# A change to a kernel

A Trainium2 kernel in raw Bass. Each change is traced through the code before it is run; then its result is given, and at the end why.

## The inputs

From the reference program:

~~~python
kernel_name = 'mk_adaln_d4_jaxref_r8_7a2975'
~~~

The reference program's inputs, by name, type and shape:

~~~text
L0_attn_x: float32 [8, 256, 128]
L0_attn_W_qkv: float32 [128, 384]
L0_attn_b_qkv: float32 [384]
L0_attn_W_out: float32 [128, 128]
L0_attn_b_out: float32 [128]
L0_ffn_norm1_w: float32 [128]
L0_ffn_norm2_w: float32 [128]
L0_ffn_Wq: float32 [128, 128]
L0_ffn_Wdkv: float32 [64, 128]
L0_ffn_Wuk: float32 [128, 64]
L0_ffn_Wuv: float32 [128, 64]
L0_ffn_Wo: float32 [128, 128]
L0_ffn_ln_g: float32 [64]
L0_ffn_ln_b: float32 [64]
L0_ffn_gate_w: float32 [4, 128]
L0_ffn_gate_b: float32 [4]
L0_ffn_W1: float32 [4, 512, 128]
L0_ffn_b1: float32 [4, 512]
L0_ffn_W2: float32 [4, 128, 512]
L0_ffn_b2: float32 [4, 128]
L0_c: float32 [8, 128]
L0_wmod: float32 [128, 768]
L1_attn_Wq: float32 [128, 128]
L1_attn_bq: float32 [128]
L1_attn_Wk: float32 [128, 128]
L1_attn_bk: float32 [128]
L1_attn_Wv: float32 [128, 128]
L1_attn_bv: float32 [128]
L1_attn_Wo: float32 [128, 128]
L1_attn_bo: float32 [128]
L1_attn_entropy_ema: float32 [16]
L1_attn_entropy_threshold: float32 [16]
L1_ffn_router_w: float32 [32, 128]
L1_ffn_router_bias: float32 [32]
L1_ffn_gate_w: float32 [32, 128, 128]
L1_ffn_up_w: float32 [32, 128, 128]
L1_ffn_down_w: float32 [32, 128, 128]
L1_ffn_sgate_w: float32 [512, 128]
L1_ffn_sup_w: float32 [512, 128]
L1_ffn_sdown_w: float32 [128, 512]
L1_c: float32 [8, 128]
L1_wmod: float32 [128, 768]
L2_attn_wq: float32 [128, 128]
L2_attn_bq: float32 [128]
L2_attn_wk: float32 [128, 128]
L2_attn_bk: float32 [128]
L2_attn_wv: float32 [128, 128]
L2_attn_bv: float32 [128]
L2_attn_wo: float32 [128, 128]
L2_attn_bo: float32 [128]
L2_ffn_proj: float32 [128, 16]
L2_ffn_C1: float32 [16, 64]
L2_ffn_Win1: float32 [129, 64]
L2_ffn_Wout1: float32 [512, 64]
L2_ffn_C2: float32 [16, 64]
L2_ffn_Win2: float32 [513, 64]
L2_ffn_Wout2: float32 [128, 64]
L2_c: float32 [8, 128]
L2_wmod: float32 [128, 768]
L3_attn_ln_gamma: float32 [128]
L3_attn_ln_beta: float32 [128]
L3_attn_w_qkv: float32 [128, 3072]
L3_attn_w_out: float32 [1024, 128]
L3_ffn_gate_w: float32 [1, 128, 8]
L3_ffn_experts: float32 [8, 128, 128]
L3_c: float32 [8, 128]
L3_wmod: float32 [128, 768]
~~~

## The kernel

This version passes the check below. Parts that the changes do not touch are left out, as marked.

~~~python
import numpy as np
from contextlib import ExitStack
import concourse.bass as bass
from concourse import mybir
F32 = mybir.dt.float32
BF16 = mybir.dt.bfloat16
F16 = mybir.dt.float16
I32 = mybir.dt.int32
U32 = mybir.dt.uint32
ALU = mybir.AluOpType
ACT = mybir.ActivationFunctionType
AX = mybir.AxisListType
P = 128
B, S, D = 8, 256, 128
T = S // P
H = 16
HD = D // H
# ... lines 18 to 53 left out
QUICK_STEPS = 3
# ... lines 55 to 81 left out
CONSTS = [("ident", P),
# ... lines 83 to 90 left out
    def __init__(self, sem, per, passes=PASSES, before=0):
        self.sem, self.per = sem, per
        self.base = {}
        total = before
        for ph in PHASES:
# ... lines 96 to 134 left out
    def __init__(self, sem, per, first=0):
        self.sem, self.per, self.first = sem, per, first
    def __call__(self, m, n):
        return (m - self.first) * self.per + n
def adaln_program(nc, x_in, c_in, const_in, ali_in, weights_in, out):
    ctx = ExitStack()
    with ctx:
# ... lines 142 to 157 left out
        def C(name, rows=P):
            at, n = consts_at[name]
            return const[0:rows, at:at + n]
        places = {ph: offsets(COLUMNS[ph]) for ph in WEIGHED}
        region = [sb(f"weights{i}", [P, max(places[ph][1] for ph in WEIGHED[i::2])]) for i in range(2)]
        def W(ph, name, rows=P):
# ... lines 164 to 168 left out
        identb = sb("identb", [P, P], BF16)
# ... lines 170 to 221 left out
        width = sb("width", [P, 1])
# ... lines 223 to 265 left out
        earlier, ones_b = parts[:, 2, 0:P], parts[:, 2, P:2 * P]
# ... lines 267 to 319 left out
        ps = ctx.enter_context(nc.psum_tensor("bank", [P, 8, 512], F32))
        pb = [ps[:, i, :] for i in range(8)]
# ... lines 322 to 444 left out
        pv_done = signal("pv_done", **pairs)
        out_psum = signal("out_psum", l1_attn=1, l2_ffn=1, l3_attn=1, l3_out=1)
        silu_spread, mod_psum, mod_taken, pad_clear, link_dve, link_pool = map(
            once, ("silu_spread", "mod_psum", "mod_taken", "pad_clear", "link_dve", "link_pool"))
# ... lines 449 to 505 left out
        mid_ready = signal("mid_ready", l1_attn=QUICK_STEPS)
# ... lines 507 to 528 left out
        def tiles(flat):
            return flat.rearrange("p (t n) -> p t n", t=T)
        def both(row):
            return row.unsqueeze(1).to_broadcast([P, T, row.shape[1]])
        def now(b):
            return 0 <= b < B
# ... lines 535 to 697 left out
        def _(pool):
            nc.gpsimd.memset(identb[:], 0.0).then_inc(masks_ready, 1)
# ... lines 700 to 713 left out
            nc.gpsimd.affine_select(out=identb[:], in_=identb[:], compare_op=ALU.not_equal, fill=1.0, base=0,
# ... lines 715 to 728 left out
            def l3_scale(h, ph="l3_attn"):
                if h % 2 == 0:
                    pool.wait_ge(rinv_ready.sem, rinv_ready(ph, 0, h // 2 + 1))
                row = tiles(probs3[h % PROBS3])
# ... lines 733 to 819 left out
            def piped(ph):
# ... lines 821 to 843 left out
                for m, there in iterations(ph):
# ... lines 845 to 875 left out
                    if m == 2 * B and ph == "l0_attn":
                        for half_in_place in stack_in:
                            pool.wait_ge(half_in_place.sem, half_in_place(m, 0))
                        split_l1(0)
# ... lines 880 to 887 left out
            def split_l1(b, ph="l1_attn"):
                part_of = lambda r: pair(slice(0, P), r, r)
                pool.wait_ge(qkv_ready.sem, qkv_ready(ph, b, 1))
                for half_in_place in stacked:
                    pool.wait_ge(half_in_place.sem, half_in_place(ph, b, 0))
                link(nc.gpsimd.tensor_copy(part_of(0), compact))
                link(nc.gpsimd.tensor_tensor(rest, compact, part_of(0), ALU.subtract))
                link(nc.gpsimd.tensor_copy(part_of(1), rest))
                nc.gpsimd.tensor_tensor(part_of(2), rest, part_of(1), ALU.subtract).then_inc(parts_ready.sem, 1)
                pool.wait_ge(parts_ready.sem, parts_ready(ph, b, 1))
# ... lines 898 to 929 left out
                step = guesses[b % 3][:, 1, :]
                pool.wait_ge(start_ready.sem, start_ready(ph, b, 1))
                first = tried_first[b % 2][:, 0, :]
                link(nc.gpsimd.tensor_tensor(start_step[:], first, step, ALU.mult))
                link(nc.gpsimd.tensor_tensor(first_gain, start_step[:], per_count, ALU.mult))
                link(nc.gpsimd.tensor_tensor(first_base, first_gain, aim_below, ALU.mult))
                nc.gpsimd.tensor_tensor(first_base, first_base, first, ALU.add).then_inc(ends_ready.sem, 1)
                pool.wait_ge(ends_ready.sem, ends_ready(ph, b, 1))
            def first_ends(b, ph="l1_attn"):
                at = b % 2
                pool.wait_ge(mid_ready.sem, mid_ready(ph, b, 1))
                first, below = tried_first[at][:, 0, :], tried_first[at][:, 1, :]
                link(nc.gpsimd.tensor_tensor(over[at][:, 0, :], first_side, start_step[:], ALU.mult))
                link(nc.gpsimd.tensor_tensor(over[at][:, 0, :], over[at][:, 0, :], first, ALU.add))
                link(nc.gpsimd.tensor_tensor(under[at][:, 0, :], over[at][:, 0, :], start_step[:], ALU.subtract))
                link(nc.gpsimd.tensor_tensor(under[at][:, 1, :], below, under_below, ALU.subtract))
                link(nc.gpsimd.tensor_tensor(under[at][:, 1, :], under[at][:, 1, :], first_side, ALU.mult))
                link(nc.gpsimd.tensor_tensor(under[at][:, 1, :], under[at][:, 1, :], under_below, ALU.add))
                link(nc.gpsimd.tensor_tensor(over[at][:, 1, :], over_below, below, ALU.subtract))
                link(nc.gpsimd.tensor_tensor(over[at][:, 1, :], over[at][:, 1, :], first_side, ALU.mult))
                nc.gpsimd.tensor_tensor(over[at][:, 1, :], over[at][:, 1, :], below, ALU.add).then_inc(ends_ready.sem, 1)
                pool.wait_ge(ends_ready.sem, ends_ready(ph, b, 2))
            def candidates(b, g, ph="l1_attn"):
                if g < CANDS:
                    pool.wait_ge(kept_ready.sem, kept_ready(ph, b, g // 2 + 1))
                if b or g >= CANDS:
                    used = b * GROUPS + g - CANDS
                    pool.wait_ge(marked_ready.sem, marked_ready(ph, used // GROUPS, used % GROUPS + 1))
                for two in (slice(0, 2), slice(2, 4)):
                    last = nc.gpsimd.tensor_tensor(cands[g % CANDS][:, two, :], group_of(b, g)[:, two, :], at_most(b, g)[:, two, :], ALU.mult)
                last.then_inc(cand_ready.sem, 1)
            def add_out(b, ph="l1_attn"):
                pool.wait_ge(out_taken.sem, out_taken(ph, b, 1))
                link(nc.gpsimd.tensor_tensor(sum_b[:], sum_b[:], both(gates1[:, b * D:(b + 1) * D]), ALU.mult))
                row = x[:, b * T:(b + 1) * T, :]
                nc.gpsimd.tensor_tensor(row, row, sum_b[:], ALU.add).then_inc(pass_done.sem, 1)
            def gather_tiles(i, ph="l1_ffn"):
                if i >= RING1:
                    pool.wait_ge(wide_turned.sem, wide_turned(ph, 0, 2 * PAIRS + i - RING1 + 1))
                for t in range(PER_GROUP):
                    at = PER_GROUP * i + t
                    nc.gpsimd.indirect_dma_start(gathered[i % RING1][:, t, :], None, h_rows,
                                                 bass.IndirectOffsetOnAxis(ap=token_of[:, at:at + 1], axis=0)).then_inc(gather_in[i % RING1], 16)
            def bring_back(b, halves_of=(0, 1), ph="l1_ffn"):
                if b >= RING1 and 0 in halves_of:
                    pool.wait_ge(gather_in[b % RING1], 16 * PER_GROUP * (GROUPS1 // RING1) + 16 * T * TOP1 * (b // RING1))
                for i in [TOP1 * (T * b + t) + i for t in halves_of for i in range(TOP1)]:
                    nc.gpsimd.indirect_dma_start(brought[:, i, :], None, y_rows,
                                                 bass.IndirectOffsetOnAxis(ap=row_index[:, i:i + 1], axis=0)).then_inc(gather_in[b % RING1], 16)
            def l1_ffn(ph="l1_ffn"):
                nc.gpsimd.iota(slot_numbers, [[1, P]], 0, 0, allow_small_or_imprecise_dtypes=True).then_inc(pair_ready.sem, 1)
                nc.gpsimd.iota(tile_numbers, [[P, TILES1]], 0, 0, allow_small_or_imprecise_dtypes=True).then_inc(pair_ready.sem, 1)
                nc.gpsimd.iota(lane, [[1, 1]], 1, 1, allow_small_or_imprecise_dtypes=True)
                nc.gpsimd.iota(token_numbers, [[4 * P, PAIRS], [1, 4]], 1, 4, allow_small_or_imprecise_dtypes=True).then_inc(pair_ready.sem, 1)
                nc.gpsimd.iota(tile_limits, [[P, 16]], 0, 0, allow_small_or_imprecise_dtypes=True).then_inc(pair_ready.sem, 1)
                wide_root(ph, 2)
                for s in range(SHARED1):
                    pool.wait_ge(silu_g.sem, silu_g(ph, 0, s + 1))
                    if s >= 2:
                        pool.wait_ge(expert_psum.sem, expert_psum(ph, 0, s - 1))
                    nc.gpsimd.tensor_tensor(shared_hid[s % 2], shared_silu[s % 2], up_copy[s % 2], ALU.mult).then_inc(hid_ready.sem, 1)
                pool.wait_ge(h_stored, 16 * PAIRS)
                pool.wait_ge(asked.sem, asked(ph, 0, 10))
                for i in range(GROUPS1):
                    gather_tiles(i)
            def l1_attn(ph="l1_attn"):
                split_l1(1)
                ask_start(0)
                for n in range(-1, B):
                    if now(n + 3):
                        front_root(n + 3)
                    if now(n):
                        for g in range(2, CANDS):
                            candidates(n, g)
                    if now(n + 1):
                        start_ends(n + 1)
                    if now(n):
                        pool.wait_ge(over_ready.sem, over_ready(ph, n, 1))
                    if now(n + 1):
                        first_ends(n + 1)
                    if now(n):
                        for g in range(CANDS, CANDS + 2):
                            candidates(n, g)
                    if now(n - 1):
                        add_out(n - 1)
                    if now(n + 3):
                        split_l1(n + 3)
                    if now(n):
                        for g in range(CANDS + 2, GROUPS):
                            candidates(n, g)
                    if now(n + 2):
                        pool.wait_ge(mid_ready.sem, mid_ready(ph, n + 1, 2))
                        guess(n + 2)
                    if now(n + 1):
                        for g in range(2):
                            candidates(n + 1, g)
                    if now(n + 2):
                        ask_start(n + 2)
                wide_root("l1_ffn", 0)
                wide_root("l1_ffn", 1)
                add_out(B - 1)
            for ph in WEIGHED:
                if ph in RUNS:
                    piped(ph)
                if ph == "l1_attn":
                    l1_attn()
                    continue
                if ph in PIPED:
                    continue
                if ph == "l3_attn":
                    l3_attn()
                    continue
                if ph == "l1_ffn":
                    l1_ffn()
                    continue
                if ph == "l2_ffn":
                    wide_root(ph, 2)
                if ph == "l3_ffn":
                    pool.wait_ge(routes_ready, 1)
                    nc.gpsimd.partition_all_reduce(colmax[:], routes[:].rearrange("p t b e -> p (t b e)"), P,
                                                   bass.bass_isa.ReduceOp.max).then_inc(sink_max, 1)
        @block.tensor
        def _(pe):
            mm = nc.tensor.matmul
            def wide_front(ph, logits):
                layer = PHASES.index(ph) // 2
                for j in range(2):
                    last = mm(pb[0][:, j * B:(j + 1) * B], W(ph, "wmod")[:, j * D:(j + 1) * D],
                              silu_c[:, layer * B:(layer + 1) * B], start=True, stop=True)
                last.then_inc(wide_mod.sem, 1)
                def turn(u):
                    pe.wait_ge(wide_ready.sem, wide_ready(ph, 0, 1 if u < PAIRS - 1 else 3))
                    for i in range(4):
                        last = nc.tensor.transpose(pb[2 + u][:, i * P:(i + 1) * P], normed_of(ph)[:, 4 * u + i, :], C("ident"))
                    last.then_inc(wide_turned.sem, 1)
                def logits_of(u):
                    n = W(ph, logits).shape[1]
                    pe.wait_ge(wide_feat.sem, wide_feat(ph, 0, u + 1))
                    for j in range(4 * u, 4 * u + 4):
                        last = mm(pb[0 if ph == "l2_ffn" and u >= 2 else 1][:, j * n:(j + 1) * n], feats[:, j // T, j % T * P:(j % T + 1) * P], W(ph, logits),
                                  start=True, stop=True)
                    if u == PAIRS - 1 or (ph == "l2_ffn" and u == 1):
                        last.then_inc(wide_logits.sem, 1)
                for u in range(PAIRS - 1):
                    turn(u)
                pe.wait_ge(wide_silu.sem, wide_silu(ph, 0, 1))
                for b in range(B):
                    last = mm(pb[6 + b // 4][:, b % 4 * D:(b % 4 + 1) * D], silu_8[:, b, :], W(ph, "wmod")[:, 2 * D:3 * D],
                              start=True, stop=True)
                last.then_inc(wide_mod.sem, 1)
                for u in range(PAIRS - 1):
                    logits_of(u)
                turn(PAIRS - 1)
                logits_of(PAIRS - 1)
            def mod_piped(ph):
                pe.wait_ge(pass_done.sem, pass_done(ph, 0, 1))
                layer = PHASES.index(ph) // 2
                for j in range(2):
                    last = mm(pb[6][:, j * B:(j + 1) * B], W(ph, "wmod")[:, j * D:(j + 1) * D],
                              silu_c[:, layer * B:(layer + 1) * B], start=True, stop=True)
                last.then_inc(mod_psum, 1)
                pe.wait_ge(silu_spread, 1 + 2 * (ph == "l2_attn"))
                spread_mod(ph, 2, scored)
            def spread_mod(ph, j, to):
                for b in range(B):
                    last = mm(to[:, b * D:(b + 1) * D], silu_n[:, b, :], W(ph, "wmod")[:, j * D:(j + 1) * D], start=True, stop=True)
                last.then_inc(mod_psum, 1)
            def scale_of_ffn(ph="l0_ffn"):
                pe.wait_ge(loaded[1], 3 * 16)
                pe.wait_ge(mod_taken, 2)
                spread_mod(ph, 1, scored)
            def mod_ffn(ph="l0_ffn"):
                spread_mod(ph, 0, turned_scores)
                spread_mod(ph, 2, ps[:, 4:6, :].rearrange("p c n -> p (c n)"))
                nc.tensor.transpose(pb[7][:, 0:P], W(ph, "n1"), C("ident"))
                nc.tensor.transpose(pb[7][:, P:2 * P], W(ph, "n2"), C("ident"))
                nc.tensor.transpose(pb[7][0:64, 2 * P:3 * P], W(ph, "lng"), C("ident"))
                nc.tensor.transpose(pb[7][0:64, 3 * P:4 * P], W(ph, "lnb"), C("ident")).then_inc(mod_psum, 1)
            def mask_diagonal(diagonal, hidden, n):
                w, groups = MASK_WIDTH, P // MASK_WIDTH
                for i in range(HPG):
                    for g in range(groups):
                        at, r = slice(w * g, w * g + w), (g + groups // HPG * i) % groups
                        of = slice(w * r, w * r + w)
                        last = mm(diagonal[at, i, :, at], identb[of, of], hidden[of, of].unsqueeze(1).to_broadcast([w, 1024 // n // HPG, w]),
# ... lines 1115 to 1172 left out
            def turn_max(m, u):
# ... lines 1174 to 1193 left out
                for t in range(T):
                    last = mm(bank[0:rows, t * P:(t + 1) * P], nmax_parts[u][:, t * rows:(t + 1) * rows], identb[:], start=True, stop=True)
                last.then_inc(nmax_psum.sem, 1)
            def turn_normed(m):
# ... lines 1198 to 1203 left out
                for t in range(T):
                    last = nc.tensor.transpose(pb[6][:, t * P:(t + 1) * P], xb[:, t, :], C("ident"))
# ... lines 1206 to 1220 left out
            def turn_latent(m):
# ... lines 1222 to 1224 left out
                for t in range(T):
                    last = nc.tensor.transpose(pb[6][0:64, t * P:(t + 1) * P], front_n[:, t, 0:64], C("ident"))
# ... lines 1227 to 1242 left out
            def turn_back(m):
# ... lines 1244 to 1250 left out
                for t in range(T):
                    for u in range(2):
                        at = (2 * t + u) * P
                        last = nc.tensor.transpose(pb[7][:, at:at + P], o_rows[u][:, t * P:(t + 1) * P], C("ident"))
                last.then_inc(back_psum.sem, 1)
            def turn_tokens(m):
                pe.wait_ge(o_ready_n.sem, o_ready_n(m, 1))
                for t in range(T):
                    last = nc.tensor.transpose(pb[7][:, t * P:(t + 1) * P], o_tokens[:, t * D:(t + 1) * D], C("ident"))
# ... lines 1260 to 1265 left out
            def keep_warm(bank, n):
                for i in range(n):
                    mm(bank[:, i % 2 * P:(i % 2 + 1) * P], C("ident"), C("ident"), start=True, stop=True)
            def turn_post(m):
# ... lines 1270 to 1275 left out
                for t in range(T):
                    last = nc.tensor.transpose(pb[7][:, t * P:(t + 1) * P], nb[:, t, :], C("ident"))
# ... lines 1278 to 1399 left out
            def l1_turn(b, ph="l1_attn"):
                pe.wait_ge(front_ready.sem, front_ready(ph, b, 1))
                if b:
                    pe.wait_ge(qkv_ready.sem, qkv_ready(ph, b - 1, 1))
                else:
                    pe.wait_ge(mod_taken, MODS[ph] + 1)
                if b >= 3:
                    pe.wait_ge(over_ready.sem, over_ready(ph, b - 3, 1))
                for t in range(T):
                    last = nc.tensor.transpose(front_bank(b)[:, t * P:(t + 1) * P], xb[:, t, :], C("ident"))
                last.then_inc(front_turned.sem, 1)
            def l1_project(b, ph="l1_attn"):
                pe.wait_ge(front_feat.sem, front_feat(ph, b, 1))
                mm(front_bank(b)[:, 0:S], W(ph, "wq"), feat_of(b), start=True, stop=True)
                mm(front_bank(b)[:, S:2 * S], W(ph, "wk"), feat_of(b), start=True, stop=True).then_inc(proj_psum.sem, 1)
            def l1_turn_keys(b, ph="l1_attn"):
                pe.wait_ge(qkv_ready.sem, qkv_ready(ph, b, 1))
                if b:
                    pe.wait_ge(qkv_ready.sem, qkv_ready(ph, b - 1, 2))
                if b >= 4:
                    pe.wait_ge(out_taken.sem, out_taken(ph, b - 4, 1))
                for t in range(T):
                    last = nc.tensor.transpose(guess_bank(b)[:, t * P:(t + 1) * P], compact[:, 1, t * P:(t + 1) * P], C("ident"))
                last.then_inc(guess_psum.sem, 1)
            def l1_gram(b, ph="l1_attn"):
                pe.wait_ge(keys_taken.sem, keys_taken(ph, b, 1))
                for t in range(T):
                    last = mm(guess_bank(b)[:, 0:P + 1], k_tokens[:, t, 0:P], k_tokens[:, t, :], start=t == 0, stop=t == T - 1)
                last.then_inc(guess_psum.sem, 1)
            def l1_spread(b, ph="l1_attn"):
                pe.wait_ge(guess_taken.sem, guess_taken(ph, b, 1))
                mm(guess_bank(b)[:, 0:S], gram, compact[:, 0, :], start=True, stop=True)
                for t in range(T):
                    last = mm(guess_bank(b)[:, S + t * H:S + (t + 1) * H], compact[:, 0, t * P:(t + 1) * P], k_sums, start=True, stop=True)
                last.then_inc(guess_psum.sem, 1)
            def l1_squares(b, ph="l1_attn"):
                pe.wait_ge(guess_taken.sem, guess_taken(ph, b, 2))
                for t in range(T):
                    last = mm(guess_bank(b)[:, S + 2 * H + t * H:S + 2 * H + (t + 1) * H], spread_q[:, t * P:(t + 1) * P], in_head, start=True, stop=True)
                last.then_inc(guess_psum.sem, 1)
            def l1_values(b, ph="l1_attn"):
                pe.wait_ge(guess_taken.sem, guess_taken(ph, b, 3))
                for t in range(T):
                    last = mm(guess_bank(b)[:, t * D:(t + 1) * D], feat_of(b)[:, t * P:(t + 1) * P], W(ph, "wv"), start=True, stop=True)
                last.then_inc(proj_psum.sem, 1)
            def l1_scores(b, h, ph="l1_attn"):
                rows_h, g = slice(64 * (h % HPG), 64 * (h % HPG) + HD * len(SLOTS)), h // HPG
                n = b * H + h
                if h % (H // 2) == 0:
                    half_in_place = stacked[h // (H // 2)]
                    pe.wait_ge(half_in_place.sem, half_in_place(ph, b, 16 * EXPANDS))
                if n >= 3:
                    pe.wait_ge(probs_ready.sem, probs_ready(ph, b, h - 2))
                bank = pb[2 + n % 3]
                for t in range(T):
                    last = mm(bank[:, t * S:(t + 1) * S], stack[rows_h, g, 0, t * P:(t + 1) * P], stack[rows_h, g, 1, :], start=True, stop=True)
                last.then_inc(scores_psum.sem, 1)
            def l1_turn_probs(b, h, ph="l1_attn"):
                g = h // 2
                pe.wait_ge(marked_ready.sem, marked_ready(ph, b, g + 1))
                if b * H + h == 0:
                    pe.wait_ge(mod_taken, MODS[ph] + 2)
                if b * H + h >= 2:
                    pe.wait_ge(probsT_ready.sem, probsT_ready(ph, b, h - 1))
                for t in range(T):
                    for k in range(T):
                        at = slice(t * S + k * P, t * S + (k + 1) * P)
                        keys = slice(k * P, (k + 1) * P)
                        mm(pb[6 + h % 2][:, at], row_of(b, 2 * h + t)[:, keys], C("ident"), start=True, stop=False, is_transpose=True)
                        last = mm(pb[6 + h % 2][:, at], unkept(b, g)[:, 2 * (h % 2) + t, keys], minus_two, start=False, stop=True)
                last.then_inc(probsT_psum.sem, 1)
            def l1_weigh(b, h, ph="l1_attn"):
                if h == 0:
                    pe.wait_ge(qkv_ready.sem, qkv_ready(ph, b, 2))
                    if b:
                        pe.wait_ge(tok_ready.sem, tok_ready(ph, b - 1, 1))
                pe.wait_ge(probsT_ready.sem, probsT_ready(ph, b, h + 1))
                wide = HD + 1
                for t in range(T):
                    for k in range(T):
                        at = t * S + k * P
                        last = mm(pb[1][:, t * S + h * wide:t * S + (h + 1) * wide], probsT[:, h % 2, at:at + P],
                                  values_of(b, k)[:, h * wide:(h + 1) * wide], start=k == 0, stop=k == T - 1)
                last.then_inc(pv_done.sem, 1)
            def l1_doubt(b, ph="l1_attn"):
                pe.wait_ge(doubts_ready.sem, doubts_ready(ph, b, 1))
                pe.wait_ge(qkv_ready.sem, qkv_ready(ph, min(b + 2, B - 1), 1))
                mm(pb[0][0:1, 2 * S - 1:2 * S], ones[:, 0:1], doubts, start=True, stop=True).then_inc(doubts_psum.sem, 1)
            def l1_turn_out(b, ph="l1_attn"):
                pe.wait_ge(tok_ready.sem, tok_ready(ph, b, 1))
                ahead = min(b + 3, B - 1)
                pe.wait_ge(qkv_ready.sem, qkv_ready(ph, ahead, 2))
                for t in range(T):
                    last = nc.tensor.transpose(pb[5][:, t * P:(t + 1) * P], tokens1[:, t, :], C("ident"))
                last.then_inc(turned.sem, 1)
            def l1_project_out(b, ph="l1_attn"):
                pe.wait_ge(feat_ready.sem, feat_ready(ph, b, 1))
                for t in range(T):
                    last = mm(pb[5][:, S + t * D:S + (t + 1) * D], feat[:, t * P:(t + 1) * P], W(ph, "wo"), start=True, stop=True)
                last.then_inc(out_psum.sem, 1)
            def l1_attn(ph="l1_attn"):
                pe.wait_ge(fall_used.sem, fall_used(2 * B - 1, E0))
                l1_turn(1)
                l1_project(1)
                for h in range(H):
                    l1_scores(0, h)
                l1_turn_keys(1)
                l1_gram(1)
                l1_spread(1)
                l1_squares(1)
                l1_spread_gates()
                for n in range(-1, B):
                    if now(n):
                        l1_doubt(n)
                    if now(n + 2):
                        l1_values(n + 2)
                    if now(n + 3):
                        l1_turn(n + 3)
                    if now(n + 2):
                        l1_scores(n + 2, 0)
                        l1_scores(n + 2, 1)
                        l1_scores(n + 2, 2)
                    if now(n):
                        l1_turn_probs(n, 0)
                        l1_turn_probs(n, 1)
                    if now(n + 3):
                        l1_project(n + 3)
                    if now(n):
                        l1_weigh(n, 0)
                    if now(n - 1):
                        l1_turn_out(n - 1)
                    if now(n):
                        l1_weigh(n, 1)
                        l1_turn_probs(n, 2)
                    if now(n + 2):
                        l1_scores(n + 2, 3)
                    if now(n - 1):
                        l1_project_out(n - 1)
                    if now(n + 2):
                        l1_scores(n + 2, 4)
                    if now(n):
                        l1_turn_probs(n, 3)
                        l1_weigh(n, 2)
                        l1_turn_probs(n, 4)
                    if now(n + 3):
                        l1_turn_keys(n + 3)
                    if now(n):
                        l1_weigh(n, 3)
                        l1_turn_probs(n, 5)
                        l1_turn_probs(n, 6)
                    if now(n + 2):
                        l1_scores(n + 2, 5)
                    if now(n):
                        l1_weigh(n, 4)
                    if now(n + 2):
                        l1_scores(n + 2, 6)
                    if now(n):
                        l1_turn_probs(n, 7)
                        l1_weigh(n, 5)
                    if now(n + 3):
                        l1_gram(n + 3)
                    if now(n + 2):
                        l1_scores(n + 2, 7)
                    if now(n):
                        l1_weigh(n, 6)
                        l1_turn_probs(n, 8)
                    if now(n + 2):
                        l1_scores(n + 2, 8)
                    if now(n + 3):
                        l1_spread(n + 3)
                    if now(n):
                        l1_weigh(n, 7)
                        l1_turn_probs(n, 9)
                        l1_turn_probs(n, 10)
                        l1_weigh(n, 8)
                    if now(n + 2):
                        l1_scores(n + 2, 9)
                        l1_scores(n + 2, 10)
                    if now(n):
                        l1_turn_probs(n, 11)
                        l1_weigh(n, 9)
                    if now(n + 2):
                        l1_scores(n + 2, 11)
                        l1_scores(n + 2, 12)
                    if now(n):
                        l1_turn_probs(n, 12)
                        l1_weigh(n, 10)
                    if now(n + 2):
                        l1_scores(n + 2, 13)
                        l1_scores(n + 2, 14)
                    if now(n + 3):
                        l1_squares(n + 3)
                    if now(n + 2):
                        l1_scores(n + 2, 15)
                    if now(n):
                        l1_turn_probs(n, 13)
                        l1_weigh(n, 11)
                        l1_weigh(n, 12)
                        l1_turn_probs(n, 14)
                        l1_turn_probs(n, 15)
                        l1_weigh(n, 13)
                        l1_weigh(n, 14)
                        l1_weigh(n, 15)
                l1_turn_out(B - 1)
                l1_project_out(B - 1)
            def shared_rise(s, ph="l1_ffn"):
# ... lines 1606 to 1624 left out
            def turn_tokens1(u, ph="l1_ffn"):
# ... lines 1626 to 1629 left out
                for i in range(4):
                    j = 4 * u + i
                    last = nc.tensor.transpose(pb[6 + u % 2][:, i * P:(i + 1) * P], feats[:, j // T, j % T * P:(j % T + 1) * P], C("ident"))
# ... lines 1633 to 1638 left out
            def name_tiles(ph="l1_ffn"):
                pe.wait_ge(asked.sem, asked(ph, 0, 4))
                mm(pb[7][0:1, 0:TILES1], expert_of_row, C("ident")[:, 0:TILES1], start=True, stop=True).then_inc(ranks_psum.sem, 1)
# ... lines 1642 to 1647 left out
            def turn_tiles(i, ph="l1_ffn"):
# ... lines 1649 to 1653 left out
                for t in range(PER_GROUP):
                    last = nc.tensor.transpose(pb[0][:, t * P:(t + 1) * P], gathered[i % RING1][:, t, :], C("ident"))
# ... lines 1656 to 1673 left out
            def turn_hidden(i, ph="l1_ffn"):
# ... lines 1675 to 1677 left out
                for t in range(PER_GROUP):
                    last = nc.tensor.transpose(pb[6][:, t * P:(t + 1) * P], shared_hid[i % 2][:, t * P:(t + 1) * P], C("ident"))
# ... lines 1680 to 1717 left out
            def l2_turn_mix(u, ph="l2_ffn"):
                for i in range(4):
                    last = nc.tensor.transpose(pb[MIX_BANKS[u]][0:E2, i * P:(i + 1) * P], mix[:, 4 * u + i, :], C("ident"))
# ... lines 1721 to 1724 left out
            def keep_dense(bank, n, of):
                for _ in range(n):
                    mm(bank, C("ident"), of, start=True, stop=True)
# ... lines 1728 to 1763 left out
            def l3_turn_front(b, ph="l3_attn"):
# ... lines 1765 to 1767 left out
                for t in range(T):
                    last = nc.tensor.transpose(pb[4 if b else 1][:, t * P:(t + 1) * P], front_n[:, t, :], C("ident"))
# ... lines 1770 to 1801 left out
            def l3_turn(h, ph="l3_attn"):
# ... lines 1803 to 1810 left out
                for t in range(T):
                    for k in range(T):
                        last = nc.tensor.transpose(pb[TURN_BANKS3[h % 2]][:, k * S + t * P:k * S + (t + 1) * P],
                                                   probs3[h % PROBS3][:, t * S + k * P:t * S + (k + 1) * P], C("ident"))
# ... lines 1815 to 1842 left out
            def early_turn(u, ph="l3_ffn"):
                pe.wait_ge(wide_ready.sem, wide_ready(ph, 0, 2 * u + 2))
                for i in range(4):
                    last = nc.tensor.transpose(pb[2 + u][:, i * P:(i + 1) * P], normed3[:, 4 * u + i, :], C("ident"))
# ... lines 1847 to 1890 left out
            def l3_route():
# ... lines 1892 to 1899 left out
                for t in range(T):
                    last = nc.tensor.transpose(pb[1][:, t * P:(t + 1) * P], twice[:, t * P:(t + 1) * P], C("ident"))
# ... lines 1902 to 1904 left out
                for t in range(T):
                    last = nc.tensor.transpose(pb[0][:, t * P:(t + 1) * P], qT[:, 2, t * P:(t + 1) * P], C("ident"))
# ... lines 1907 to 1912 left out
            def l3_back(u):
                pe.wait_ge(gated_ready.sem, gated_ready("l3_out", u, 1))
                for j in range(2 * T):
                    last = nc.tensor.transpose(pb[2 + u][:, j * P:(j + 1) * P], gated[u % 2][:, j * P:(j + 1) * P], C("ident"))
                last.then_inc(rows_psum.sem, 1)
            def l3_out():
                keep_dense(pb[7], 2, W("l3_ffn", "experts")[:, 0:4 * D])
                pe.wait_ge(sink_next, SUMS3 + 3)
                for u in range(PAIRS):
                    for i in range(2):
                        for t in range(T):
                            j = t * B + 2 * u + i
                            last = mm(pb[2 + u][:, (i * T + t) * P:(i * T + t + 1) * P], winner[:, j:j + 1].to_broadcast([P, P]), identb[:],
# ... lines 1926 to 1972 left out
        def _(dve):
# ... lines 1974 to 2107 left out
            def intake_values(ph, b):
                dve.wait_ge(proj_psum.sem, proj_psum(ph, b, 2))
                V_.tensor_tensor(V[:, :, 0:D], tiles(pb[5][:, S:S + T * D]), both(W(ph, "bv")), ALU.add).then_inc(qkv_ready.sem, 1)
# ... lines 2111 to 2193 left out
            def post_sum(m):
                h = h_ring[:, m % H_RING]
                dve.wait_ge(result_psum.sem, result_psum(m, 1))
                V_.tensor_tensor(h, h, tiles(pb[7][:, S:S + T * D]), ALU.add).then_inc(result_taken.sem, 1)
# ... lines 2198 to 2209 left out
            def pick_expert(m, ph="l0_ffn"):
# ... lines 2211 to 2220 left out
                link(V_.tensor_tensor(order, order, both(C("first")), ALU.mult))
# ... lines 2222 to 2343 left out
            def result_piped(m):
# ... lines 2345 to 2347 left out
                V_.tensor_tensor(sum_b[:], tiles(pb[7][:, S:S + T * D]), both(W(ph, "bo")), ALU.add).then_inc(result_taken.sem, 1)
# ... lines 2349 to 2466 left out
            def l1_keep_counts(ph="l1_attn"):
# ... lines 2468 to 2477 left out
                for i in range(HPG):
                    then(V_.tensor_reduce(in_head.rearrange("p (u a i) -> p u a i", u=2, i=HPG)[:, :, :, i],
                                          C("ident").rearrange("p (i u d a) -> p i u a d", i=HPG, u=2, a=HALF)[:, i], AX.X, ALU.add))
# ... lines 2481 to 2508 left out
            def bisect(ph, b):
# ... lines 2510 to 2517 left out
                link(V_.memset(width[:], SEARCH_SPAN / 2))
                link(V_.memset(mid_p[:], SEARCH_LO + SEARCH_SPAN / 2))
                linkup()
                with dve.Fori(0, SEARCH_STEPS) as it:
# ... lines 2522 to 2526 left out
                    then(V_.scalar_tensor_tensor(low[:], above[:], width[:, 0:1], low[:], ALU.mult, ALU.add), it)
                    then(V_.tensor_scalar(width[:], width[:], 0.5, None, ALU.mult), it)
                    then(V_.tensor_scalar(mid_p[:], low[:], width[:, 0:1], None, ALU.add), it)
# ... lines 2530 to 2615 left out
            def l1_max(b, h, ph="l1_attn"):
# ... lines 2617 to 2621 left out
                V_.tensor_reduce(nmax[:, h, :], tiles(pb[2 + n % 3]), AX.X, ALU.max, negate=True).then_inc(max_ready.sem, 1)
            def count_below(b, it, ph="l1_attn"):
# ... lines 2624 to 2627 left out
                else:
                    dve.wait_ge(mid_ready.sem, mid_ready(ph, b, it))
# ... lines 2630 to 2634 left out
            def first_move(b, ph="l1_attn"):
# ... lines 2636 to 2641 left out
                V_.tensor_tensor(tried[b % 2][:, 0, :], first_base, part, ALU.subtract).then_inc(mid_ready.sem, 1)
# ... lines 2643 to 2668 left out
            def second_move(b, ph="l1_attn"):
                narrow(b, 1)
                between(b).then_inc(mid_ready.sem, 1)
            def settle_on(b, ph="l1_attn"):
# ... lines 2673 to 2682 left out
                V_.copy_predicated(tried[at][:, 0, :], short.bitcast(I32), over[at][:, 0, :]).then_inc(mid_ready.sem, 1)
            def count_kept(b, first, end, ph="l1_attn"):
                at = b % 2
                if first == 0:
                    dve.wait_ge(mid_ready.sem, mid_ready(ph, b, QUICK_STEPS))
# ... lines 2688 to 2713 left out
            def settle_doubt(b, ph="l1_attn"):
# ... lines 2715 to 2722 left out
                V_.tensor_tensor(past, C("order8").unsqueeze(1).to_broadcast([P, ROWS1, LEFT]),
# ... lines 2724 to 2739 left out
            def weighed(b, ph="l1_attn"):
# ... lines 2741 to 2744 left out
                o1 = tiles(pb[1])[:, :, 0:wide].rearrange("p t (h d) -> p t h d", h=H)
# ... lines 2746 to 2752 left out
            def l1_result(b, ph="l1_attn"):
# ... lines 2754 to 2756 left out
                V_.tensor_tensor(sum_b[:], tiles(pb[5][:, S:S + T * D]), both(W(ph, "bo")), ALU.add).then_inc(out_taken.sem, 1)
# ... lines 2758 to 2776 left out
            def l1_attn(ph="l1_attn"):
                dve.wait_ge(pass_done.sem, pass_done(ph, 0, 1))
                link(V_.tensor_scalar(minus_two, C("ident"), -2.0, None, ALU.mult))
# ... lines 2780 to 3125 left out
            def l2_cut(h, ph="l2_ffn"):
                z, zs, rest, mean, meansq, root, tau = (of_half(i, h) for i in range(9, 16))
                flat = lambda i: half2(rows(i, 1), h)
                of_rank = lambda name: C(name).unsqueeze(1).to_broadcast([P, 8, E2])
# ... lines 3130 to 3235 left out
            def l3_max(h, ph="l3_attn"):
# ... lines 3237 to 3239 left out
                V_.tensor_reduce(nmax[:, h % H, :], tiles(pb[h % 4][:]), AX.X, ALU.max, negate=True).then_inc(max_ready.sem, 1)
# ... lines 3241 to 3245 left out
            def l3_rope(q, j, ph="l3_attn"):
# ... lines 3247 to 3250 left out
                V_.tensor_tensor(products3[j][0], tiles(pb[5][:]), both(W(ph, ("cosq", "cosk")[j])), ALU.mult)
                V_.tensor_tensor(products3[j][1], tiles(pb[5][:]), both(W(ph, ("sinq", "sink")[j])), ALU.mult).then_inc(rope_ready.sem, 1)
            def l3_take_out(b, ph="l3_attn"):
# ... lines 3254 to 3256 left out
                V_.tensor_copy(sum_b[:], tiles(pb[6][:, 0:T * D])).then_inc(out_taken.sem, 1)
# ... lines 3258 to 3342 left out
            def l3_route():
# ... lines 3344 to 3362 left out
                for r in range(ROUNDS3):
# ... lines 3364 to 3369 left out
                    if r == 3:
                        then(V_.tensor_tensor(side_rank, side_rank, C("expert1"), ALU.add))
# ... lines 3372 to 3479 left out
        def _(act):
# ... lines 3481 to 3644 left out
            def l1_take_keys(b, ph="l1_attn"):
                act.wait_ge(guess_psum.sem, guess_psum(ph, b, 1))
                nc.scalar.activation(k_tokens[:, :, 0:P], tiles(guess_bank(b)[:, 0:T * P]), ACT.Copy).then_inc(keys_taken.sem, 1)
# ... lines 3648 to 3654 left out
            def l1_count(b, it, first, end, ph="l1_attn"):
                at = (tried if it else tried_first)[b % 2]
                if it:
                    act.wait_ge(mid_ready.sem, mid_ready(ph, b, it))
# ... lines 3659 to 3866 left out
            def l3_take_values(q, ph="l3_attn"):
# ... lines 3868 to 3871 left out
                nc.scalar.activation(V[:, :, at:at + S], tiles(pb[7][:]), ACT.Copy).then_inc(v_ready.sem, 1)
# ... lines 3873 to 3927 left out
def shape_constants():
    out = {"ident": np.eye(P)}
# ... lines 3930 to 3969 left out
def swap_halves(w, width):
    n = w.shape[0]
    return w.reshape(n, -1, 2, width // 2)[:, :, ::-1].reshape(n, -1)
# ... lines 3973 to 4015 left out
    for i, ph in enumerate(WEIGHED):
# ... lines 4017 to 4023 left out
def side_by_side(cols, parts):
    at, n = offsets(cols)
    out = np.zeros((P, n), np.float32)
    for name, (first, width) in at.items():
        part = parts[name]
        assert part.shape[1] == width, (name, part.shape, width)
        out[:part.shape[0], first:first + width] = part
# ... lines 4031 to 4040 left out
    for ph in WEIGHED:
# ... lines 4042 to 4048 left out
~~~

## The check

Each version is built for the chip and then run in the instruction-level simulator with its race detector on. The run must end, and the outputs must be finite and agree with the reference within bounds. A version can fail by a data race, a semaphore race, a deadlock, NaN or inf, wrong values, a read of memory that it has not written, or a refusal by the build. The simulator fills memory that was never written with NaN and refuses most reads of bytes that still belong to an earlier tile.

## Change 1, to the kernel above

~~~diff
--- before.py
+++ after.py
@@ -1481,6 +1481,13 @@
                         last = mm(pb[1][:, t * S + h * wide:t * S + (h + 1) * wide], probsT[:, h % 2, at:at + P],
                                   values_of(b, k)[:, h * wide:(h + 1) * wide], start=k == 0, stop=k == T - 1)
                 last.then_inc(pv_done.sem, 1)
+                l1_keep_warm(2)
+            def l1_keep_warm(n):
+                beside = tiles(pb[1])[:, :, H * (HD + 1):S]
+                width = S - H * (HD + 1)
+                of_ident = C("ident").bitcast(BF16)[:, 0:T * width].rearrange("p (t n) -> p t n", t=T)
+                for i in range(n):
+                    mm(beside, identb[:], of_ident, start=True, stop=True)
             def l1_doubt(b, ph="l1_attn"):
                 pe.wait_ge(doubts_ready.sem, doubts_ready(ph, b, 1))
                 pe.wait_ge(qkv_ready.sem, qkv_ready(ph, min(b + 2, B - 1), 1))
@@ -1520,6 +1527,7 @@
                         l1_scores(n + 2, 1)
                         l1_scores(n + 2, 2)
                     if now(n):
+                        l1_keep_warm(16)
                         l1_turn_probs(n, 0)
                         l1_turn_probs(n, 1)
                     if now(n + 3):
~~~

### Trace

1. Hunk 1 adds `l1_keep_warm(2)` at the end of `l1_weigh`, after `last.then_inc(pv_done.sem, 1)`. It also defines `l1_keep_warm(n)`: n matmuls into `pb[1]`, stationary `identb`, moving a bf16 view of `C("ident")`, no wait and no increment. Hunk 2 adds `l1_keep_warm(16)` in the round loop under `if now(n)`, before `l1_turn_probs(n, 0)`. Buffers touched: PSUM bank 1, `identb`, `const`. No semaphore changes.

2. Shapes. HD = 128 // 16 = 8, so H * (HD + 1) = 144 and width = 256 - 144 = 112. `tiles(pb[1])` is [128, 2, 256]; `beside` is [128, 2, 112], columns 144..255 and 400..511 of one 512-column bank. `C("ident")` is [128, 128]; if `const` is F32, its bf16 view is [128, 256], of which 0:224 is cut into [128, 2, 112]. Output and moving counts agree at 224, within one bank and below 512.

3. Are the operands legal? Stationary and moving are both BF16 in SBUF, output is F32 PSUM. The halves of fp32 0.0 and 1.0 read as bf16 are 0, 0x3F80: finite. The allocation line of `const` is left out, but the fp32 width fits this view.

4. Is `identb` written before the read? Pool's `memset(identb[:], 0.0)` and `affine_select` come at its start, and PE multiplies with `identb[:]` in `turn_max` and the mask work, phases earlier. The wait on `masks_ready` in PE is in left-out lines; PE has used the matrix before this phase.

5. Does `start=True` damage an accumulation? It clears the written bits of all of bank 1. Each pair in `l1_weigh` is `start=k == 0, stop=k == T - 1`, two adjacent matmuls. For h = 0, t = 0 covers columns 0..8, t = 1 columns 256..264, and both are closed before the added call. PE executes matmuls in program order and bits, not data, are cleared, so columns already finished keep their sums. No value is lost here.

6. Do the written bytes overlap results? Head 15 at t = 0 ends at column 144, at t = 1 at 400. `beside` starts at 144 and 400. Bytes are disjoint.

7. Who else accesses bank 1? DVE in `weighed`: `o1 = tiles(pb[1])[:, :, 0:wide]`, rearranged with h=H, so it covers all sixteen heads and must follow the sixteenth `pv_done` of the pass. Its return signal is `tok_ready`, which PE meets at `l1_weigh(n + 1, 0)`: `pe.wait_ge(tok_ready.sem, tok_ready(ph, b - 1, 1))`.

8. Run n = 0, h = 15. The last pv matmul raises `pv_done` to 16, the count that `weighed` waits for. PE then issues two matmuls into bank 1 with no wait. DVE reads columns 0..143 and 256..399 of bank 1. Does disjointness of columns save it? The Trainium skill's PSUM page says that two engines on one bank and quadrant at once collide even at disjoint columns, and that guarding goes by bank, not address. All 128 partitions are shared, so all four quadrants meet.

9. Then round n = 1: `l1_doubt(1)`, `l1_values(3)`, `l1_turn(4)`, three `l1_scores`, then `l1_keep_warm(16)`. Does an earlier wait cover `tok_ready` of pass 0? The printed waits are `doubts_ready`, `qkv_ready`, `guess_taken`, `front_ready`, `over_ready`, `probs_ready`; whether one implies `weighed(0)` depends on DVE's left-out order. The `tok_ready` wait itself stands later, in `l1_weigh(1, 0)`. Whatever that answer, the pair of step 8 has no such waits before it.

10. Middle heads, say n = 3, h = 7: two extra matmuls follow while DVE has not yet been released by h = 15, so they are harmless. Last pass n = 7: after h = 15 the two matmuls meet `weighed(7)`; `l1_turn_out(7)` waits on `tok_ready` only afterwards.

11. First trip, n = 0: `l1_keep_warm(16)` precedes the wait `mod_taken, MODS[ph] + 2` in `l1_turn_probs(0, 0)`. The banks of `l1_spread_gates` are left out, so nothing is claimed. Hang: no wait or increment was added, so semaphore counts stay put.

12. Weighing: values, bits and shapes hold. What fails is that PE writes bank 1 after `pv_done` has freed DVE to read the same bank and before its `tok_ready` wait. The forecast is a PSUM bank conflict between the warming matmuls and the read in `weighed`, met first at the end of pass 0.

Verdict before the run: it fails with a data race (chance of passing: 10 in 100).

### Result

The version failed with a data race.

~~~text
PsumBankConflict: PSUM bank conflict (core 0): DVE READ(bank) and the earlier PE WRITE(bank) both use PSUM bank 1, partitions 0-31, and nothing orders them: the earlier instruction is PE instruction #3614 and engine DVE is only synchronized with PE instructions through #3594.
Prior Instruction I-8256 :  PE Matmult out=[dt.float32@bank_set+656:[[4096, 128], [256, 2], [1, 112]]] in=[dt.bfloat16@const_set:[[346, 128], [1, 224]], dt.bfloat16@identb_set:[[128, 128], [1, 128]]] start_tensor_calc=True stop_tensor_calc=True tile_size=(128, 128) tile_position=(0, 0) 
Current Instruction I-20796 : DVE TensorScalarPtr wait:S[pv_done]>=16 out=[dt.float32@O_set+256:[[2048, 128], [1, 32]]] in=[dt.float32@colmax_set:[[128, 128], [1, 2], [2, 16]], 0.0000000001, dt.float32@bank_set+520:[[4096, 128], [256, 2], [9, 16]]] op0=AluOpType.mult reverse0=False op1=AluOpType.add reverse1=False apply_transpose=False is_tensor_scalar_addr=False is_scalar_tensor_tensor=True is_tensor_tensor_scan=False negate_second_output=False  update:S[link_dve]++1
~~~

## Trying a fix

Step 12 forecast the conflict: at `wait:S[pv_done]>=16` DVE is synchronized with PE through #3594, while warming matmul #3614 writes bank 1 unordered. The pairs must precede their head's `pv_done`; the sixteen, exposed as step 9 feared, need a bank already handed back, `pb[6]`, without an earlier `tok_ready` wait.

~~~diff
--- before.py
+++ after.py
@@ -1460,4 +1460,5 @@
                 if b * H + h == 0:
                     pe.wait_ge(mod_taken, MODS[ph] + 2)
+                    l1_keep_warm(pb[6], 16)
                 if b * H + h >= 2:
                     pe.wait_ge(probsT_ready.sem, probsT_ready(ph, b, h - 1))
@@ -1475,4 +1476,5 @@
                         pe.wait_ge(tok_ready.sem, tok_ready(ph, b - 1, 1))
                 pe.wait_ge(probsT_ready.sem, probsT_ready(ph, b, h + 1))
+                l1_keep_warm(pb[1], 2)
                 wide = HD + 1
                 for t in range(T):
@@ -1482,7 +1484,6 @@
                                   values_of(b, k)[:, h * wide:(h + 1) * wide], start=k == 0, stop=k == T - 1)
                 last.then_inc(pv_done.sem, 1)
-                l1_keep_warm(2)
-            def l1_keep_warm(n):
-                beside = tiles(pb[1])[:, :, H * (HD + 1):S]
+            def l1_keep_warm(bank, n):
+                beside = tiles(bank)[:, :, H * (HD + 1):S]
                 width = S - H * (HD + 1)
                 of_ident = C("ident").bitcast(BF16)[:, 0:T * width].rearrange("p (t n) -> p t n", t=T)
@@ -1528,5 +1529,6 @@
                         l1_scores(n + 2, 2)
                     if now(n):
-                        l1_keep_warm(16)
+                        if n:
+                            l1_keep_warm(pb[6], 16)
                         l1_turn_probs(n, 0)
                         l1_turn_probs(n, 1)
~~~

Each pair now follows the waits of `l1_weigh` and precedes its `pv_done`. For n >= 1, the previous round's wait for `probsT_ready` at 16 has freed bank 6; at n = 0 the sixteen follow `marked_ready` and `mod_taken`. The following transposes overwrite the warming columns. No count or wait changes. The remaining risk is a left-out user of bank 6 or a problem with the bf16 view that the conflict hid. Chance of passing: 90 in 100.

The patched version passed the check.

The run confirms both placements in the simulator; the patched version was not run on a chip. The patch cures the fault with no new wait. It gives up warming after each head's products and, at n = 0, before `marked_ready`. "The pairs must precede their head's `pv_done`" holds for head 15 of the last pass alone; moving the pairs of the other fifteen heads was unneeded. "Exposed" for the sixteen, and bank 6 being free, rest on left-out lines.

## Why change 1 failed

The PSUM page gives the rule: engines are kept apart by bank and quadrant, not by address. It reports `PSUM_COLLISION`, status 1004 and mostly wrong reader data, so a chip whose accesses overlap is harmed (not run). Before the change, PE's next write that names `pb[1]` in the printed l1 rounds came behind the `tok_ready` wait at `h == 0`; the lines of `front_bank` and `guess_bank` are left out.

The trace in hindsight. Step 8's rule decided it: between head 15's `pv_done` and the `tok_ready` wait PE writes `pb[1]`, and disjoint columns do not help. If the write that the message names is from the call of sixteen, it also settles the doubt step 9 left open: no earlier wait orders that write with `weighed`. Step 12 places the first meeting at the pair ending pass 0, but the named matmul is 20 instructions past the last one that DVE is synchronized with, so it is likely from the later call. The message does not name the call. Step 10 holds for the middle heads: their pairs precede the sixteenth `pv_done` of the pass even where the change put them. Step 4's order for `identb` and step 9's view of DVE rested on left-out lines. One statement is false: step 9's list of printed waits omits the `half_in_place` wait that `l1_scores(3, 0)` makes; the verdict does not rest on it.

To carry over. When filler matmuls are added to unused columns of a PSUM bank, find the signal that lets another engine read that bank and the wait by which PE gets it back. Any PE write between the two to the same bank and quadrants that no other wait orders against that read can collide with it, however disjoint its columns.
